# A change to a kernel

A Trainium2 kernel in raw Bass. Each change is traced through the code before it is run; then its result is given, and at the end why.

## The inputs

The reference program's inputs, by name, type and shape:

~~~text
x: float32 [8, 128, 512]
itok_B_3_7: int32 [8]
itok_Bx16_0_63: int32 [8, 16]
itok_B_207_1644: int32 [8]
L0_cond_A: float32 [8, 512, 16]
L0_cond_B: float32 [8, 16, 512]
L0_attn_weight_qkv: float32 [6144, 512]
L0_attn_weight_proj: float32 [512, 4096]
L0_cond2_Wq: float32 [4096, 512]
L0_cond2_Wk: float32 [1024, 512]
L0_cond2_Wv: float32 [1024, 512]
L0_cond2_Wo: float32 [512, 4096]
L0_cond2_q_norm_w: float32 [128]
L0_cond2_k_norm_w: float32 [128]
L0_cond2_k_cache: float32 [64, 32, 8, 128]
L0_cond2_v_cache: float32 [64, 32, 8, 128]
L0_ffn_W_base: float32 [512, 512]
L0_ffn_b_base: float32 [512]
L0_ffn_W_gate: float32 [8, 512]
L0_ffn_A: float32 [8, 16, 512]
L0_ffn_B: float32 [8, 512, 16]
~~~

## The kernel

This version passes the check below. Parts that the changes do not touch are left out, as marked.

~~~python
from contextlib import ExitStack
import numpy as np
import concourse.bass as bass
from concourse import mybir
F32 = mybir.dt.float32
F32R = mybir.dt.float32r
BF16 = mybir.dt.bfloat16
I32 = mybir.dt.int32
U32 = mybir.dt.uint32
ALU = mybir.AluOpType
ACT = mybir.ActivationFunctionType
AX = mybir.AxisListType
P = 128
N = 8
HID = 512
NC_ = HID // P
R = 16
G = 8
# ... lines 19 to 21 left out
CACHED = 512
KC = CACHED // P
# ... lines 24 to 31 left out
TILES_W = 10
# ... lines 33 to 36 left out
def block_program(nc, x, ids_adapter, table_pages, cache_len, lora_a, lora_b, w_qkv, w_proj, wq, wk, wv, wo,
# ... lines 38 to 41 left out
    with ctx:
# ... lines 43 to 92 left out
        pT_hi = at("pT_hi", [P, KC + 1, QW], F32R, 80)
        pT_lo = at("pT_lo", [P, KC + 1, QW], F32R, 90)
# ... lines 95 to 106 left out
        kraw = at("kraw", [P, 2, KC, P], F32, 188)
        vraw = at("vraw", [P, 2, KC, P], F32, 192)
        tab = at("tab", [P, 2, 4, P], F32, 196)
        mask = at("mask", [P, 2, KEYS], BF16, 200)
        v_hi = at("v_hi", [P, KC + 1, P], F32R, 202.5)
        v_lo = at("v_lo", [P, KC + 1, P], F32R, 133)
# ... lines 113 to 131 left out
        before = at("before", [P, E, E], F32, 182)
        ident = at("ident", [P, P], F32, 205)
        zl = at("zl", [P, N, R], F32, 205.5)
        SM = 206.0
# ... lines 136 to 149 left out
        idx_a = at("idx_a", [P, N * KC], I32, SM + 0.53125)
        idx_b = at("idx_b", [P, N * KC], I32, SM + 0.65625)
        slot8 = at("slot8", [P, 1], I32, SM + 0.78125)
        kvown = at("kvown", [P, 2, P], F32, SM + 0.8125)
# ... lines 154 to 168 left out
        v_rows = v_cache.rearrange("a s g d -> (a s g) d")
# ... lines 170 to 228 left out
        vg_in = [sem(f"vg_in{i}") for i in range(2)]
        init3 = sem("init3")
        t_full = sem("t_full")
# ... lines 232 to 255 left out
        vs_hi = sem("vs_hi")
        vs_lo = sem("vs_lo")
# ... lines 258 to 291 left out
        PRO = HG + 2
        def groups_of(n, last):
            if last:
                w = [f"L{i}" for i in range(7) if i // 2 + 1 == n] + [f"Y{i}" for i in range(2) if N - 2 + i == n]
            else:
                w = [f"W{W_FIRST[n] + i}" for i in range(W_COUNT[n])] if W_COUNT[n] else []
            nxt = not (last and n == N - 1)
            return w + ["K"] * nxt + ["D0", "D1", "D2"] + ["q"] * nxt + ["D3", "DS"]
        PER_G = sum(len(groups_of(n, False)) for n in range(N))
        assert PER_G % 2 == 0
        def t_index(n, name, last):
            i = sum(len(groups_of(m, last)) for m in range(n)) + groups_of(n, last).index(name)
            return i, (PRO + i) % 2
# ... lines 305 to 321 left out
        def t_freed(i, name):
            kind, j = name[0], int(name[1])
            if kind == "W":
# ... lines 325 to 343 left out
        def hi_lo_target(name, g, kpar1, lo):
# ... lines 345 to 351 left out
            if name == "DS":
                return pT[:, KC, :], HID
            if name[0] == "D":
                h = int(name[1])
                return pT[:, 0:KC, h * P:(h + 1) * P], HID
# ... lines 357 to 364 left out
        def wait_alone(eng, s, value):
            eng.wait_ge(s, value)
            eng.sem_inc(waits_alone, 1)
        block = ctx.enter_context(nc.Block())
        @block.sync
        def _(sp):
            sp.dma_start(id_sb[:], ids_adapter.rearrange("(o n) -> o n", o=1)).then_inc(id_in, 16)
            for n in range(0, N, 2):
                sp.dma_start(xin[:, n:n + 2, :], x[n:n + 2].rearrange("n b i -> b n i")).then_inc(x_in[n // 2], 16)
            def load_w(g):
                sp.dma_start(wraw[g % 2][:], w_qkv[g * 6 * P:(g + 1) * 6 * P, :].rearrange("(t p) o -> p t o", p=P)
                             ).then_inc(wq_in[g % 2], 16)
            def load_wp(g):
                sp.dma_start(wpraw[g % 2][:], w_proj[:, g * QW:(g + 1) * QW].rearrange("(t p) e -> p t e", p=P)
                             ).then_inc(wp_in[g % 2], 16)
            load_w(0)
            load_wp(0)
            sp.wait_ge(id_in, 16)
            for n in range(N):
                a_id = sp.value_load(id_sb[0:1, n:n + 1], min_val=0, max_val=7)
                sp.dma_start(aall[:, n, :, :].rearrange("p j r -> p (j r)"),
                             lora_a[bass.ds(a_id, 1), :, :].rearrange("a (p j) r -> (a p) (j r)", j=NC_)
                             ).then_inc(lora_in, 16)
            load_w(1)
            load_wp(1)
            def load_tables(n, par):
                sp.dma_start(tab[:, par, :, :].rearrange("p a d -> p (a d)"), tab_d[n]).then_inc(tab_in[par], 16)
                sp.dma_start(mask[:, par, 0:CACHED], mask_d[n]).then_inc(tab_in[par], 16)
            def load_wtile(g, t, slot):
                if t < HG:
                    src = wq[bass.ds(g * QW + t * P, P), :]
                elif t == HG:
                    src = wk[bass.ds(g * P, P), :]
                elif t == HG + 1:
                    src = wv[bass.ds(g * P, P), :]
                else:
                    src = wo[(t - 6) * P:(t - 5) * P, bass.ds(g * QW, QW)]
                sp.dma_start(wtile[:, slot, :], src).then_inc(wt_in[slot], 16)
            def scatter(g, h):
                sp.wait_ge(fo_lo, HG * g + h + 1)
                for tp in range(4):
                    sp.dma_start(fv[g % 2][2 * R * h:2 * R * h + 2 * R, tp, :, :].rearrange("p a m -> p (a m)"
                                                                                          ).bitcast(F32),
                                 st[2 * R * tp:2 * R * tp + 2 * R, h, :, :].rearrange("p a m -> p (a m)").bitcast(F32)
                                 ).then_inc(fv_in[g % 2], 16)
            for g in range(G):
                if g == 0:
                    sp.wait_ge(tb, TB_ALL)
                    for n in range(N):
                        sp.dma_start(tab_d[n], tabs[:, n, :, :].rearrange("p a d -> p (a d)")).then_inc(tab_out, 16)
                        sp.dma_start(mask_d[n], maskall[:, n, :]).then_inc(tab_out, 16)
                for h in range(HG):
                    scatter(g, h)
                if g + 2 < G:
                    load_w(g + 2)
                    load_wp(g + 2)
                if g == G - 2:
                    sp.dma_start(wraw[0][:, 0:HG, :], wq[0:QW, :].rearrange("(t p) i -> p t i", p=P)
                                 ).then_inc(w0_in, 16)
                    sp.dma_start(wraw[0][:, HG, :], wk[0:P, :]).then_inc(w0_in, 16)
                    sp.dma_start(wraw[0][:, HG + 1, :], wv[0:P, :]).then_inc(w0_in, 16)
                    sp.dma_start(wpraw[0][:], wo[:, 0:QW].rearrange("(t p) e -> p t e", p=P)).then_inc(w0_in, 16)
                if g == 1:
                    sp.wait_ge(tab_out, 32 * N)
                    load_tables(0, 0)
                    load_tables(1, 1)
            for s in range(N):
                sp.wait_ge(out2_done, N * (G - 1) + s + 1)
                sp.dma_start(x2_d[s], xin[:, s, :]).then_inc(x2_out[s % 2], 16)
# ... lines 434 to 440 stand in the diff
                for name in groups_of(n, last):
                    if name[0] == "W" and int(name[1:]) + 2 < TILES_W:
# ... lines 443 to 448 stand in the diff
            for g in range(G - 1):
# ... lines 450 to 456 stand in the diff
                    sp.dma_start(earaw[:], ex_a.rearrange("e r i -> (e r) i")).then_inc(lw_in, 16)
                    sp.dma_start(gateraw[:], w_gate).then_inc(lw_in, 16)
                    for e in range(E):
                        sp.dma_start(ebraw[:, e, :, :].rearrange("p j r -> p (j r)"),
                                     ex_b[e].rearrange("(p j) r -> p (j r)", j=NC_)).then_inc(lw_in, 16)
# ... lines 462 to 467 stand in the diff
            for n in range(2):
                sp.dma_start(x2r[:, n, :], x2_d[n]).then_inc(x2r_in[n], 16)
            for n in range(N):
                sp.wait_ge(fin_done, n + 1)
                sp.dma_start(out[n], fin[:, n % 2, :]).then_inc(fin_out[n % 2], 16)
                if n + 2 < N:
                    sp.dma_start(x2r[:, n % 2, :], x2_d[n + 2]).then_inc(x2r_in[n % 2], 16)
            for i in range(2):
                sp.wait_ge(fin_out[i], 16 * (N // 2))
        @block.gpsimd
        def _(pool):
            pool.memset(ident[:], 0.0).then_inc(ident_ok, 1)
            pool.wait_ge(ident_ok, 1)
            pool.affine_select(out=ident[:], in_=ident[:], compare_op=ALU.not_equal, fill=1.0, base=0,
                               pattern=[[-1, P]], channel_multiplier=1).then_inc(ident_ok, 1)
            pool.wait_ge(adapt_in, 32)
            pool.tensor_scalar(rows_b[:], adapt[:], float(R), None, ALU.mult).then_inc(row_ok, 1)
            pool.wait_ge(row_ok, 1)
            pool.tensor_tensor(rows_b[:], rows_b[:], row16[:], ALU.add).then_inc(row_ok, 1)
            pool.wait_ge(row_ok, 2)
            pool.indirect_dma_start(bsel[:, :], None, b_rows,
                                    bass.IndirectOffsetOnAxis(rows_b[:, 0:1].bitcast(U32), 0)).then_inc(bsel_in, 16)
            pool.memset(blockmask[:], 1.0).then_inc(bmask_ok, 1)
            pool.iota(tok[:], pattern=[[0, 1]], base=0, channel_multiplier=1,
                      allow_small_or_imprecise_dtypes=True).then_inc(iota_ok, 1)
            pool.iota(keyidx[:], pattern=[[1, CACHED]], base=0, channel_multiplier=0,
                      allow_small_or_imprecise_dtypes=True).then_inc(iota_ok, 1)
            pool.iota(slot8[:], pattern=[[0, 1]], base=0, channel_multiplier=8).then_inc(iota_ok, 1)
            pool.wait_ge(bmask_ok, 1)
            pool.affine_select(out=blockmask[:], in_=blockmask[:], compare_op=ALU.is_ge, fill=0.0, base=0,
                               pattern=[[-R, N]], channel_multiplier=1).then_inc(bmask_ok, 1)
            pool.wait_ge(bmask_ok, 2)
            pool.affine_select(out=blockmask[:], in_=blockmask[:], compare_op=ALU.is_ge, fill=0.0, base=R - 1,
                               pattern=[[R, N]], channel_multiplier=-1).then_inc(bmask_ok, 1)
            pool.memset(halfs[:], -0.5).then_inc(iota_ok, 1)
            pool.memset(mask[:, :, CACHED:KEYS], 0.0).then_inc(iota_ok, 1)
            pool.wait_ge(bsel_in, 16)
            pool.wait_ge(pages_in, 16)
            pool.wait_ge(iota_ok, 5)
            for q in range(4):
                rows = slice(PAGE * q, PAGE * q + PAGE)
                pool.tensor_scalar(idx_a[rows, :], pages[rows, :].rearrange("p (m q) -> p m q", q=4)[:, :, q],
                                   float(PAGE * G), float(-PAGE * G * q), ALU.mult, ALU.add).then_inc(idx_ok, 1)
# ... lines 511 to 518 stand in the diff
                                            ).then_inc(arrived[par], 16)
            def z_products(g, s):
                if s == 0:
                    pool.wait_ge(prob, 4 * (g + 1))
                    if g == 0:
                        pool.wait_ge(tab_out, 32 * N)
                        pool.wait_ge(zl_done, 1)
                    else:
                        pool.wait_ge(zt_full, 5 * g)
                for tp in range(s // 2 + 1):
                    pr = pairs_p[:, s, tp, :, :].unsqueeze(3).broadcast_to([P, HG, 2, R])
                    zz = zl[:, 2 * tp:2 * tp + 2, :].unsqueeze(1).broadcast_to([P, HG, 2, R])
                    out = z[:, Z_FIRST[s] + tp, :].rearrange("p (h t r) -> p h t r", h=HG, r=R)
                    ins = pool.tensor_tensor(out, pr, zz, ALU.mult)
                ins.then_inc(z_done, 1)
            for g in range(G):
                for s in range(N):
                    z_products(g, s)
                if g in (3, 4):
# ... lines 538 to 549 stand in the diff
                wait_alone(pool, st_pool, J * 3 + 2)
# ... lines 551 to 557 stand in the diff
                more = not (last and n >= N - 2)
                if n == 0 and not last:
                    pool.tensor_scalar(idx_b[:], idx_a[:], 1.0, None, ALU.add).then_inc(ix_ok, 1)
                    wait_alone(pool, ix_ok, g * 2 + 1)
                idx = idx_a if n < N - 2 else idx_b
                if more:
                    wait_alone(pool, t_full, g * PER_G + PRO + sum(len(groups_of(m, last)) for m in range(n)))
                    gather(k_rows, kraw, kg_in, idx, (n + 2) % N, par)
                wait_alone(pool, vg_in[par], (g * 4 + n // 2 + 1) * 64)
                wait_alone(pool, pv_full, J + 1)
                pool.tensor_copy(v_hi[:, 0:KC, :], vraw[:, par, :, :]).then_inc(vc_hi, 1)
# ... lines 569 to 579 stand in the diff
                    pool.tensor_copy(idx_a[:], idx_b[:]).then_inc(ix_ok, 1)
                    wait_alone(pool, ix_ok, g * 2 + 2)
                    wait_alone(pool, kg_in[1], (g * 4 + 5) * 64)
                    wait_alone(pool, vg_in[1], (g * 4 + 5) * 64)
                    wait_alone(pool, kg_in[0], (g * 4 + 5) * 64)
                    wait_alone(pool, vg_in[0], (g * 4 + 5) * 64)
            for g in range(G - 1):
                for n in range(N):
# ... lines 588 to 594 stand in the diff
            pool.wait_ge(akv_full, N * G)
            pool.memset(before[:], 1.0).then_inc(bias_ok, 1)
            pool.wait_ge(bias_ok, 1)
            pool.affine_select(out=before[:], in_=before[:], compare_op=ALU.is_gt, fill=0.0, base=0,
                               pattern=[[1, E], [-1, E]], channel_multiplier=0).then_inc(bias_ok, 1)
            pool.wait_ge(bias_in, 16)
            for n in range(N):
                pool.wait_ge(x2r_in[n % 2], 16 * (n // 2 + 1))
                pool.tensor_tensor(x2r[:, n % 2, :], x2r[:, n % 2, :], bias_b[:], ALU.add).then_inc(x2b, 1)
        def mm3(pe, o, l_hi, l_lo, r_hi, r_lo, start, stop):
            pe.matmul(o, l_hi, r_lo, start=start, stop=False)
            pe.matmul(o, l_lo, r_hi, start=False, stop=False)
            return pe.matmul(o, l_hi, r_hi, start=False, stop=stop)
        @block.tensor
        def _(pe):
            pe.wait_ge(ident_ok, 2)
            for n in range(N):
                pe.wait_ge(x_in[n // 2], 16)
                if n >= 2:
                    pe.wait_ge(xt_act, n - 1)
                for c in range(NC_):
                    mm = pe.transpose(ps_t[n % 2][:, c * P:(c + 1) * P], xin[:, n, c * P:(c + 1) * P], ident[:])
                mm.then_inc(xt_full, 1)
            def ring(i, name, srcs):
                pos = t_pos(i, name)
                if pos >= 2:
                    freed, count = t_freed(*T_RING[pos - 2])
                    pe.wait_ge(freed, count)
                for c, src in enumerate(srcs):
                    mm = pe.transpose(ps_t[pos % 2][:, c * P:(c + 1) * P], src, ident[:])
                return mm
            def w_group(g, t):
                if t == 0:
                    pe.wait_ge(wq_in[g % 2], 16 * (g // 2 + 1))
                raw = wraw[g % 2][:, t, :].rearrange("p (o j) -> p o j", j=NC_)
                ring(g, f"W{t}", [raw[:, :, j] for j in range(NC_)]).then_inc(w_full, 1)
            def p_group(g, h):
                if h == 0:
                    pe.wait_ge(wp_in[g % 2], 16 * (g // 2 + 1))
                ring(g, f"P{h}", [wpraw[g % 2][:, ot, h * P:(h + 1) * P] for ot in range(NC_)]).then_inc(p_full, 1)
            def z_group(i, j):
                g = i - 1
                pe.wait_ge(z_done, N * g + Z_OF[4 * j + 3] + 1)
                ring(i, f"Z{j}", [z[:, 4 * j + c, :] for c in range(4)]).then_inc(zt_full, 1)
            def c_group(t):
                if t == 0:
                    pe.wait_ge(w0_in, 64)
                ring(G, f"C{t}", [wraw[0][:, t, c * P:(c + 1) * P] for c in range(NC_)]).then_inc(w0_full, 1)
            def fold(g, t):
                pe.wait_ge(w_done, 6 * g + t + 1)
                if g >= 1 and t == 0:
                    pe.wait_ge(fo_lo, HG * (g - 1) + 3)
                if g >= 1 and t == 4:
                    pe.wait_ge(fo_lo, HG * g)
# ... lines 649 to 790 left out
            def transposed(idx, bank, outs_ins):
                pe.wait_ge(t_lo, idx + 1)
                for o, i in outs_ins:
                    mm = pe.transpose(ps_t[bank][:, o * P:(o + 1) * P], i, ident[:])
                return mm.then_inc(t_full, 1)
            def w_tile(idx, bank, t, arrivals):
                pe.wait_ge(wt_in[t % 2], arrivals)
                transposed(idx, bank, [(c, wtile[:, t % 2, c * P:(c + 1) * P]) for c in range(NC_)])
            def k_group(idx, bank, g, n):
                pe.wait_ge(kg_in[n % 2], (g * 4 + n // 2 + 1) * 64)
                transposed(idx, bank, [(c, kraw[:, n % 2, c, :]) for c in range(KC)])
# ... lines 802 to 858 left out
            def values(cs, own_group, last_head_group):
                for c in cs:
                    if c == 0:
                        pe.wait_ge(t_lo, last_head_group + 1 + 2)
                    if c == KC:
                        pe.wait_ge(t_lo, own_group + 1 + 2)
                    mm = mm3(pe, ps_o[:, :], v_hi[:, c, :], v_lo[:, c, :], pT_hi[:, c, :], pT_lo[:, c, :],
                             c == 0, c == KC)
                if cs[-1] == KC:
# ... lines 868 to 875 left out
            def late_group(i, bank, t):
# ... lines 877 to 880 left out
                elif t == 4:
                    transposed(i, bank, [(c, earaw[:, c * P:(c + 1) * P]) for c in range(NC_)])
                elif t == 5:
                    pe.wait_ge(t_lo, i + 1)
                    for c in range(NC_):
                        mm = pe.transpose(ps_t[bank][:, c * P:c * P + E], gateraw[:, c * P:(c + 1) * P],
                                          ident[0:E, 0:E])
                    mm.then_inc(t_full, 1)
                else:
                    pe.wait_ge(eb_ok, 1)
                    transposed(i, bank, [(j, ebj[:, j, :, :].rearrange("p e r -> p (e r)")) for j in range(NC_)])
            def step(g, n, first, last):
                J = g * N + n
                base = g * PER_G + PRO
                par = n % 2
                names = groups_of(n, last)
                first = first and n == 0
                nxt = not (last and n == N - 1)
                n1 = (n + 1) % N
                wpar1 = (g + (n == N - 1)) % 2
                wpar0 = (g + (n == 0)) % 2
                start = base + t_index(n, names[0], last)[0]
                def idx(name):
                    i, bank = t_index(n, name, last)
                    return base + i, bank
                def scores(h, halves=(0, 1)):
                    s, q = ps_s[h % 2], slice(h * P, (h + 1) * P)
                    if 0 in halves:
                        pe.wait_ge(s_read, J * 4 + h + 1)
                        mm3(pe, s[:, 0:HALF], qT_hi[:, q], qT_lo[:, q], kT_hi[:, par, 0:HALF],
                            kT_lo[:, par, 0:HALF], True, True)
                    if 1 in halves:
                        if h == 0:
                            pe.wait_ge(kt_lo, J + 1)
                        mm3(pe, s[:, HID:HID + HALF], qT_hi[:, q], qT_lo[:, q], kT_hi[:, par, HALF:KEYS],
                            kT_lo[:, par, HALF:KEYS], True, True).then_inc(s_full, 1)
                def probs_group(h):
                    pe.wait_ge(p_dve if h < 2 else p_act, J * 2 + h % 2 + 1)
                    transposed(*idx(f"D{h}"), [(c, sm[:, h, c * P:(c + 1) * P]) for c in range(KC)])
                pe.wait_ge(t_lo, start + (2 if first else 0))
                scores(0, [0])
                scores(1, [0])
                scores(0, [1])
                scores(1, [1])
                for name in names:
                    if name[0] == "L":
                        late_group(*idx(name), int(name[1:]))
                    if name[0] == "Y":
                        m = int(name[1:])
                        pe.wait_ge(f_done, N * (G - 1) + m + 2)
                        transposed(*idx(name), [(c, y[:, m, c * P:(c + 1) * P]) for c in range(NC_)])
                    if name[0] == "W":
                        t = int(name[1:])
                        w_tile(*idx(name), t, g * (16 * TILES_W // 2) + 16 * (t // 2 + 1))
# ... lines 935 to 940 stand in the diff
                    pe.wait_ge(rq_done, J + 1)
                    pe.wait_ge(sqq_done, (J + 1) * HG + 1)
                    if n == N - 1:
                        pe.wait_ge(t_lo, base + t_index(6, "W9", last)[0] + 1 + 2)
                    project_q(n1, wpar1, [0, 1])
                probs_group(0)
                scores(2)
                if nxt:
                    project_q(n1, wpar1, [2, 3])
                probs_group(1)
                scores(3)
                if not nxt:
                    pe.wait_ge(sqq_done, G * N * HG + 1)
                    base_product(0)
                    pe.wait_ge(s_read, G * N * HG + 2)
                    gate(0)
                if not first:
                    pe.wait_ge(o_lo, J)
                if nxt:
                    pe.wait_ge(vs_lo, J + 1)
                    project_kv(n1, wpar1)
                probs_group(2)
                if not first:
                    if nxt:
                        pe.wait_ge(kv_copied, J + 2)
                    out_proj(wpar0, [0])
                if nxt:
                    pe.wait_ge(rq_done, J + 2)
                    transposed(*idx("q"), [(h, rope_a[:, h, :]) for h in range(HG)])
                if not first:
                    out_proj(wpar0, [1])
                    out_proj(wpar0, [2])
                probs_group(3)
                if not first:
                    out_proj(wpar0, [3])
                if nxt:
                    pe.wait_ge(s_read, J * 4 + 4 + 2)
                    own_k(J + 1)
                transposed(*idx("DS"), [(h, sm[:, h, CACHED:KEYS]) for h in range(HG)])
            def y_transposes(n):
                pe.wait_ge(f_done, N * (G - 1) + n + 2)
                if n < 4:
                    pe.wait_ge(t_lo, END + n - 1)
                else:
                    pe.wait_ge(yt_done, n - 3)
                for c in range(NC_):
                    mm = pe.transpose(yt_bank(n)[:, c * P:(c + 1) * P], y[:, n, c * P:(c + 1) * P], ident[:])
                mm.then_inc(yt_full, 1)
            def yt_ready(n):
                if n < 2:
                    pe.wait_ge(t_lo, (G - 1) * PER_G + PRO + sum(len(groups_of(m, True)) for m in range(N - 2 + n)) + 1
                               + 2)
                else:
                    pe.wait_ge(yt_done, n - 1)
            def gate(n):
                yt_ready(n)
                if n >= 2:
                    pe.wait_ge(ht_done, n - 1)
                for c in range(NC_):
                    mm = mm3(pe, ps_b[:, (n % 2) * HID:(n % 2) * HID + P + E], x2T_hi[:, c, n, :],
                             x2T_lo[:, c, n, :], gaT_hi[:, c, :], gaT_lo[:, c, :], c == 0, c == NC_ - 1)
                mm.then_inc(g_full, 1)
            def base_product(n):
                yt_ready(n)
                if n >= 3:
                    pe.wait_ge(fin_done, n - 2)
                for c in range(NC_):
                    mm = mm3(pe, base_bank(n), x2T_hi[:, c, n, :],
                             x2T_lo[:, c, n, :], wbT_hi[:, c, :], wbT_lo[:, c, :], c == 0, False)
            def hw_transpose(n):
                pe.wait_ge(hw_done, n + 1)
                pe.transpose(hw_bank(n), hw[:, n % 2, :, :].rearrange("p e r -> p (e r)"), ident[:]
                             ).then_inc(ht_full, 1)
            def experts(n):
                pe.wait_ge(ht_done, n + 1)
                pe.matmul(base_bank(n), hwT[:, n % 2, :], ebT[:, :], start=False, stop=True).then_inc(d_full, 1)
            for n in range(N):
                step(0, n, True, False)
            for g in range(1, G - 1):
                for n in range(N):
                    step(g, n, False, False)
            for n in range(N):
                step(G - 1, n, False, True)
            y_transposes(2)
            base_product(1)
            gate(1)
            pe.wait_ge(f_done, G * N)
            pe.wait_ge(vc_lo, G * N)
            values(range(KC + 1), END - 1, END - 2)
            hw_transpose(0)
            y_transposes(3)
            gate(2)
            experts(0)
            base_product(2)
            pe.wait_ge(o_lo, G * N)
            out_proj((G - 1) % 2, range(HG))
            hw_transpose(1)
            y_transposes(4)
            gate(3)
            experts(1)
            for n in range(4, N):
                hw_transpose(n - 2)
                if n + 1 < N:
                    y_transposes(n + 1)
                gate(n)
                base_product(n - 1)
                experts(n - 2)
            hw_transpose(N - 2)
            base_product(N - 1)
            experts(N - 2)
            hw_transpose(N - 1)
            experts(N - 1)
        @block.scalar
        def _(act):
            act.dma_start(adapt[:], ids_adapter.rearrange("(n o) -> n o", o=1).unsqueeze(1).broadcast_to([N, R, 1])
                          ).then_inc(adapt_in, 16)
            act.dma_start(row16[:], row_d).then_inc(adapt_in, 16)
            act.dma_start(len_i[:], cache_len.rearrange("(o n) -> o n", o=1).broadcast_to([P, N])).then_inc(small_in, 16)
            act.dma_start(freqs[:], freq_d.broadcast_to([P, 64])).then_inc(small_in, 16)
            act.dma_start(qn_b[:], q_norm.rearrange("(o d) -> o d", o=1).broadcast_to([P, P])).then_inc(small_in, 16)
            act.dma_start(kn_b[:], k_norm.rearrange("(o d) -> o d", o=1).broadcast_to([P, P])).then_inc(small_in, 16)
            act.dma_start(pages[:], table_pages.rearrange("(o n) k -> o (n k)", o=1).broadcast_to([P, N * 16])
                          ).then_inc(pages_in, 16)
            for n in range(N):
                act.wait_ge(xt_full, n + 1)
                act.activation(xT[:, :, n, :], ps_t[n % 2][:, :].rearrange("p (c b) -> p c b", c=NC_), ACT.Copy
                               ).then_inc(xt_act, 1)
            def ring(i, name):
                return ps_t[t_pos(i, name) % 2]
            def w_copy(g, t):
                act.wait_ge(w_full, 6 * g + t + 1)
                act.activation(wT[:, t, :, :], ring(g, f"W{t}")[:, :].rearrange("p (c b) -> p c b", c=NC_), ACT.Copy
                               ).then_inc(w_done, 1)
            def p_copy(g, h):
                act.wait_ge(p_full, HG * g + h + 1)
                act.activation(wpT_hi[:, h, :], ring(g, f"P{h}")[:, :], ACT.Copy).then_inc(p_hi, 1)
            def z_copy(i, j):
                act.wait_ge(zt_full, 5 * (i - 1) + j + 1)
                if i == 1 and j == 0:
                    act.wait_ge(sin_ok, 2)
                    act.wait_ge(tb, TB_ALL)
                act.activation(zT_hi[:, 4 * j:4 * j + 4, :].rearrange("p k m -> p (k m)"), ring(i, f"Z{j}")[:, :],
                               ACT.Copy).then_inc(zt_hi, 1)
            def c_copy(t):
                act.wait_ge(w0_full, t + 1)
# ... lines 1086 to 1154 left out
            def copy_hi(idx, bank, dst, width=HID):
                act.wait_ge(t_full, idx + 1)
# ... lines 1157 to 1160 left out
            def copy_kv(J):
                act.wait_ge(akv_full, J + 1)
                act.activation(kvown[:, :, :].rearrange("p a d -> p (a d)"), ps_o[:, 0:2 * P], ACT.Copy
                               ).then_inc(kv_copied, 1)
            def square_k(J, par):
                act.wait_ge(kv_copied, J + 1)
                act.activation(rope_b[:, HG, :], kvown[:, 0, :], ACT.Square, accum_out=ss[:, par, HG:HG + 1]
# ... lines 1168 to 1198 left out
            def late_copy(idx, bank, i):
                act.wait_ge(t_full, idx + 1)
# ... lines 1201 to 1206 left out
            def step(g, n, first, last):
                first = first and n == 0
                J = g * N + n
                base = g * PER_G + PRO
                names = groups_of(n, last)
                nxt = not (last and n == N - 1)
                kpar1 = 1 - n % 2
                def group(name):
                    i, bank = t_index(n, name, last)
                    if name[0] == "L":
                        late_copy(base + i, bank, int(name[1:]))
                        return
                    dst, width = hi_lo_target(name, g, kpar1, 0)
                    copy_hi(base + i, bank, dst, width)
# ... lines 1221 to 1224 left out
                def own_v_hi():
                    act.wait_ge(kv_copied, J + 1)
                    act.wait_ge(pv_full, J + 1)
                    act.activation(v_hi[:, KC, :], kvown[:, 1, :], ACT.Copy).then_inc(vs_hi, 1)
# ... lines 1229 to 1264 left out
            for n in range(N):
                step(0, n, True, False)
            for g in range(1, G - 1):
                for n in range(N):
                    step(g, n, False, False)
            for n in range(N):
                step(G - 1, n, False, True)
# ... lines 1272 to 1302 left out
        def _(dve):
# ... lines 1304 to 1388 left out
            def soft_max(g):
# ... lines 1390 to 1395 left out
                dve.tensor_tensor(soft_rows(), sc, rmax[:, :].unsqueeze(2).broadcast_to([P, N * HG, N]), ALU.subtract
# ... lines 1397 to 1409 left out
            def p_low(g, h):
                dve.wait_ge(p_hi, HG * g + h + 1)
                dve.tensor_tensor(wpT_lo[:, h, :], ring(g, f"P{h}")[:, :], wpT_hi[:, h, :].bitcast(F32), ALU.subtract
                                  ).then_inc(p_lo, 1)
            def z_low(i, j):
                dve.wait_ge(zt_hi, 5 * (i - 1) + j + 1)
                hi = zT_hi[:, 4 * j:4 * j + 4, :].rearrange("p k m -> p (k m)")
                dve.tensor_tensor(zT_lo[:, 4 * j:4 * j + 4, :].rearrange("p k m -> p (k m)"), ring(i, f"Z{j}")[:, :],
                                  hi.bitcast(F32), ALU.subtract).then_inc(zt_lo, 1)
            def c_low(t):
                dve.wait_ge(w0_hi, t + 1)
                dve.tensor_tensor(w_dst(wa_lo, wo_lo, 0, t),
                                  ring(G, f"C{t}")[:, :].rearrange("p (c m) -> p c m", c=NC_),
                                  w_dst(wa_hi, wo_hi, 0, t).bitcast(F32), ALU.subtract).then_inc(w0_lo, 1)
            def fold_low(g):
                dve.wait_ge(fvs_hi_ok, g + 1)
                dve.tensor_tensor(fvs_lo[:, :], ps_a[:, 5 * P:6 * P], fvs_hi[:, :].bitcast(F32), ALU.subtract
                                  ).then_inc(fvs_ok, 1)
            def out_low(g, h):
# ... lines 1429 to 1431 left out
                dve.tensor_tensor(st[:, h, 1, :], f_bank(h), st[:, h, 0, :].bitcast(F32), ALU.subtract
# ... lines 1433 to 1439 left out
            def x2_low(s):
                dve.wait_ge(x2t_hi, s + 1)
                dve.tensor_tensor(x2T_lo[:, :, s, :], f_bank(s).rearrange("p (c b) -> p c b", c=NC_),
                                  x2T_hi[:, :, s, :].bitcast(F32), ALU.subtract).then_inc(x2t_lo, 1)
# ... lines 1444 to 1528 left out
            def copy_lo(idx, bank, hi, lo, width=HID):
                dve.wait_ge(t_hi, idx + 1)
# ... lines 1531 to 1533 left out
                dve.tensor_tensor(lo, src, hi.bitcast(F32), ALU.subtract).then_inc(t_lo, 1)
# ... lines 1535 to 1551 left out
            def own_k_lo(J, par):
                dve.wait_ge(kt_hi, J + 1)
                dve.tensor_tensor(kT_lo[:, par, CACHED:KEYS], ps_k, kT_hi[:, par, CACHED:KEYS].bitcast(F32),
                                  ALU.subtract).then_inc(kt_lo, 1)
            def rope_k(J, par):
                k = kvown[:, 0, :]
# ... lines 1558 to 1597 left out
            def output_lo(count):
                dve.wait_ge(o_hi, count)
                dve.tensor_tensor(oT_lo[:, :, :].rearrange("p h m -> p (h m)"), ps_o[:, :],
                                  oT_hi[:, :, :].rearrange("p h m -> p (h m)").bitcast(F32), ALU.subtract
# ... lines 1602 to 1604 left out
                if new and m == 0:
                    for i in range(2):
                        dve.wait_ge(x2_out[i], 16 * (N // 2))
                if new:
                    dve.tensor_copy(y[:, m, :], ps_o[:, :]).then_inc(f_done, 1)
                else:
                    dve.tensor_tensor(y[:, m, :], ps_o[:, :], y[:, m, :], ALU.add).then_inc(f_done, 1)
            def step(g, n, first, last):
                J = g * N + n
                base = g * PER_G + PRO
                par = n % 2
                names = groups_of(n, last)
                nxt = not (last and n == N - 1)
                w = [m for m in names if m[0] in "WLY"]
                def group(name):
                    i, bank = t_index(n, name, last)
                    if name[0] == "L":
                        dve.wait_ge(t_hi, base + i + 1)
                        if name == "L6":
                            dve.sem_inc(t_lo, 1)
                        else:
                            lo, src = late_parts(bank, int(name[1:]), 1)
                            hi, _ = late_parts(bank, int(name[1:]), 0)
                            dve.tensor_tensor(lo, src, hi.bitcast(F32), ALU.subtract).then_inc(t_lo, 1)
                        return
                    hi, width = hi_lo_target(name, g, 1 - par, 0)
                    lo, _ = hi_lo_target(name, g, 1 - par, 1)
                    copy_lo(base + i, bank, hi, lo, width)
                def least(h):
                    wait_alone(dve, s_full, J * 4 + h + 1)
                    if h == 0:
                        wait_alone(dve, st_done, J + 1)
                        wait_alone(dve, tab_in[par], (g * 4 + n // 2 + 1) * 32)
                    halves = ps_s[h % 2][:, :].rearrange("p (b k) -> p b k", b=2)[:, :, 0:HALF]
                    dve.tensor_tensor_reduce(out=sm[:, h, :].rearrange("p (b k) -> p b k", b=2), in0=halves,
                                             in1=mask[:, par, :].rearrange("p (b k) -> p b k", b=2),
                                             scale=qs[:, par, h:h + 1], scalar=3.0e38, op0=ALU.add, op1=ALU.min,
                                             accum_out=mn[:, h:h + 1]).then_inc(s_read, 1)
                def reciprocal(h):
                    dve.wait_ge(e_done, J * 4 + h + 1)
                    dve.reciprocal(rd[:, h:h + 1], den[:, h:h + 1]).then_inc(r_done, 1)
                def normalise(h):
                    reciprocal(h)
                    dve.wait_ge(r_done, J * 4 + h + 1)
                    dve.tensor_scalar(sm[:, h, :], sm[:, h, :], rd[:, h:h + 1], None, ALU.mult).then_inc(p_dve, 1)
                if first and n == 3:
                    dve.wait_ge(init3, 1)
                least(0)
                least(1)
                if w:
                    group(w[0])
                normalise(0)
                normalise(1)
                if len(w) > 1:
# ... lines 1659 to 1667 stand in the diff
                least(2)
                tab_g[:] = [g + (n == N - 1), (n + 1) % N]
                if nxt:
                    rope_q_parts(J + 1, 1 - par)
                reciprocal(2)
                if nxt:
                    rope_q_half(1 - par, 1)
                least(3)
                group("D1")
                if nxt:
                    rope_q(J + 1)
                reciprocal(3)
                group("D2")
                if nxt:
                    rope_k(J + 1, 1 - par)
                    group("q")
                group("D3")
                if nxt:
                    own_k_lo(J + 1, 1 - par)
                if not (first and n < 1):
                    add_output(J, (n - 1) % N, first)
                group("DS")
                if first and n == 2:
                    dve.memset(y[:, N - 1, :], 0.0).then_inc(init3, 1)
            for n in range(N):
                step(0, n, True, False)
            for g in range(1, G - 1):
                for n in range(N):
                    step(g, n, False, False)
            for n in range(N):
                step(G - 1, n, False, True)
            def y_low(n):
                dve.wait_ge(yt_hi, n - 1)
                dve.tensor_tensor(x2T_lo[:, :, n, :], yt_bank(n)[:, :].rearrange("p (c m) -> p c m", c=NC_),
                                  x2T_hi[:, :, n, :].bitcast(F32), ALU.subtract).then_inc(yt_done, 1)
            RT = 11
            def route(n):
                i = n % 2
                g_ps = ps_b[:, i * HID:i * HID + P + E]
                e, p, sel, keep, wgt = (routes[:, i, m, :] for m in range(5))
                neg_max, total, inv, s2 = (route1[:, i, m:m + 1] for m in range(4))
                gt, eq = pairs[:, i, 0, :, :], pairs[:, i, 1, :, :]
                c = [n * RT]
                def after_last():
                    dve.wait_ge(rt, c[0])
                def chained(ins):
                    c[0] += 1
                    ins.then_inc(rt, 1)
                dve.wait_ge(g_full, n + 1)
                dve.tensor_reduce(neg_max, g_ps[:, P:P + E], AX.X, ALU.max, negate=True).then_inc(gm, 1)
                dve.wait_ge(ge, n + 1)
                chained(dve.reciprocal(inv, total))
                after_last()
                chained(dve.tensor_scalar(p, e, inv, None, ALU.mult))
# ... lines 1722 to 1796 left out
~~~

## The check

Each version is built for the chip and then run in the instruction-level simulator with its race detector on. The run must end, and the outputs must be finite and agree with the reference within bounds. A version can fail by a data race, a semaphore race, a deadlock, NaN or inf, wrong values, a read of memory that it has not written, or a refusal by the build. The simulator fills memory that was never written with NaN and refuses most reads of bytes that still belong to an earlier tile. The race detector takes semaphore waits and drains, with what follows from them, as order. Queue order serves between TensorE's matmuls and transposes, except in the row-tile case below; on another engine it does not order a compute instruction's write after an earlier compute instruction's read, whatever the distance. It also counts as data races, when nothing orders them, two engines on one PSUM bank and 32-partition quadrant, reads included; two matmuls from different row tiles of one tiling mode into one bank and quadrant; and two Pool instructions in which different Q7 cores both read or both write the same 16 partitions, the cores being counted from each operand's start partition. A wait on an engine's compute instruction covers its earlier compute instructions. Most reads of SBUF or PSUM bytes last written under another tensor's name are refused, padding included.

## Change 1, to the kernel above

~~~diff
--- before.py
+++ after.py
@@ -434,7 +434,7 @@
             def step(g, n, last):
                 J = g * N + n
                 base = g * PER_G + PRO
-                if not last and n == 0:
+                if g == 0 and n == 0:
                     wait_alone(sp, t_full, base)
                     load_wtile(g + 1, 0, 0)
                     load_wtile(g + 1, 1, 1)
@@ -443,6 +443,10 @@
                         t = int(name[1:])
                         wait_alone(sp, t_full, base + t_index(n, name, last)[0] + 1)
                         load_wtile(g + 1, t + 2, t % 2)
+                    elif name[0] == "W" and g + 2 < G:
+                        t = int(name[1:])
+                        wait_alone(sp, t_full, base + t_index(n, name, last)[0] + 1)
+                        load_wtile(g + 2, t + 2 - TILES_W, t % 2)
                 if not (last and n >= N - 2):
                     wait_alone(sp, s_read, J * 4 + 4 + 2)
                     load_tables((n + 2) % N, n % 2)
@@ -450,7 +454,6 @@
                 for n in range(N):
                     step(g, n, False)
             for n in range(N):
-                step(G - 1, n, True)
                 if n == 0:
                     sp.wait_ge(akv_full, N * (G - 1))
                     sp.dma_start(wbraw[:], w_base.rearrange("(t p) i -> p t i", p=P)).then_inc(lw_in, 16)
@@ -462,6 +465,7 @@
                     sp.wait_ge(f_full, N * (G - 1))
                     sp.dma_start(bias_b[:], b_base.rearrange("(o i) -> o i", o=1).broadcast_to([P, HID])
                                  ).then_inc(bias_in, 16)
+                step(G - 1, n, True)
             for i in range(2):
                 sp.wait_ge(x2_out[i], 16 * (N // 2))
             sp.wait_ge(akv_full, N * G)
@@ -511,8 +515,8 @@
             pool.wait_ge(idx_ok, 4)
             pool.tensor_tensor(idx_a[:], idx_a[:], slot8[:].broadcast_to([P, N * KC]), ALU.add).then_inc(idx_ok, 1)
             pool.wait_ge(idx_ok, 5)
-            def gather(rows_d, raw, arrived, idx, n, par):
-                for c in range(KC):
+            def gather(rows_d, raw, arrived, idx, n, par, chunks=range(KC)):
+                for c in chunks:
                     k = n * KC + c
                     pool.indirect_dma_start(raw[:, par, c, :], None, rows_d,
                                             bass.IndirectOffsetOnAxis(idx[:, k:k + 1].bitcast(U32), 0)
@@ -538,12 +542,13 @@
                     gather(k_rows, kraw, kg_in, idx_a, g - 3, g - 3)
                 if g in (5, 6):
                     gather(v_rows, vraw, vg_in, idx_a, g - 5, g - 5)
-            def stats(J, par):
+            def stats_k(J, par):
                 wait_alone(pool, sq_done, J + 1)
                 pool.tensor_scalar(ms[:, par, HG:], ss[:, par, HG:], 1.0 / P, EPS_RMS, ALU.mult, ALU.add
                                    ).then_inc(st_pool, 1)
                 wait_alone(pool, st_pool, J * 3 + 1)
                 pool.tensor_tensor(rs[:, par, HG:], ms[:, par, HG:], halfs[:, HG:], ALU.pow).then_inc(rms_k, 1)
+            def stats_q(J, par):
                 wait_alone(pool, sqq_done, (J + 1) * HG + 1)
                 pool.tensor_scalar(ms[:, par, 0:HG], ss[:, par, 0:HG], 1.0 / P, EPS_RMS, ALU.mult, ALU.add
                                    ).then_inc(st_pool, 1)
@@ -551,7 +556,8 @@
                 pool.tensor_tensor(rs[:, par, 0:HG], ms[:, par, 0:HG], halfs[:, 0:HG], ALU.pow).then_inc(st_pool, 1)
                 wait_alone(pool, st_pool, J * 3 + 3)
                 pool.tensor_scalar(qs[:, par, :], rs[:, par, 0:HG], -SCALE, None, ALU.mult).then_inc(st_done, 1)
-            stats(0, 0)
+            stats_k(0, 0)
+            stats_q(0, 0)
             def step(g, n, last):
                 J = g * N + n
                 par = n % 2
@@ -569,11 +575,18 @@
                 wait_alone(pool, vc_hi, J + 1)
                 pool.tensor_tensor(v_lo[:, 0:KC, :], vraw[:, par, :, :], v_hi[:, 0:KC, :].bitcast(F32),
                                    ALU.subtract).then_inc(vc_lo, 1)
+                wait_alone(pool, vs_hi, J + 1)
+                pool.tensor_tensor(v_lo[:, KC, :], kvown[:, 1, :], v_hi[:, KC, :].bitcast(F32), ALU.subtract
+                                   ).then_inc(vs_lo, 1)
                 if more:
                     wait_alone(pool, vc_lo, J + 1)
-                    gather(v_rows, vraw, vg_in, idx, (n + 2) % N, par)
+                    gather(v_rows, vraw, vg_in, idx, (n + 2) % N, par, range(KC - 1))
                 if not (last and n == N - 1):
-                    stats(J + 1, 1 - par)
+                    stats_k(J + 1, 1 - par)
+                if more:
+                    gather(v_rows, vraw, vg_in, idx, (n + 2) % N, par, range(KC - 1, KC))
+                if not (last and n == N - 1):
+                    stats_q(J + 1, 1 - par)
                 if n == N - 1 and not last:
                     wait_alone(pool, kg_in[1], (g * 4 + 4) * 64)
                     wait_alone(pool, vg_in[1], (g * 4 + 4) * 64)
@@ -588,7 +601,7 @@
                     step(g, n, False)
             for n in range(N):
                 step(G - 1, n, True)
-                if n == 0:
+                if n == 2:
                     pool.wait_ge(lw_in, 16 * LATE_DMAS)
                     pool.tensor_copy(ebj[:, :, :, :], ebraw[:, :, :, :].rearrange("p e j r -> p j e r")
                                      ).then_inc(eb_ok, 1)
@@ -935,6 +948,7 @@
                 if not first:
                     pe.wait_ge(f_done, J)
                     pe.wait_ge(vc_lo, J)
+                    pe.wait_ge(vs_lo, J)
                     values(range(KC + 1), start - 1, start - 2)
                 if nxt:
                     k_group(*idx("K"), g + (n == N - 1), n1)
@@ -1659,9 +1673,6 @@
                     group(w[1])
                 if not (first and n < 1):
                     output_lo(J)
-                dve.wait_ge(vs_hi, J + 1)
-                dve.tensor_tensor(v_lo[:, KC, :], kvown[:, 1, :], v_hi[:, KC, :].bitcast(F32), ALU.subtract
-                                  ).then_inc(vs_lo, 1)
                 if nxt:
                     group("K")
                 group("D0")
~~~

### Trace

1. The hunks, in order.
 - Sync `step`: the first-tile `load_wtile` pair is limited to `g == 0`. An `elif` on tiles W8 and W9 loads tiles 0 and 1 of group `g + 2` into `wtile` slots 0 and 1 (`wt_in`).
 - Sync last group: `step(G - 1, n, True)` moves below the late weight and bias loads.
 - Pool `gather`: gains a `chunks` argument.
 - Pool `stats`: splits into `stats_k` and `stats_q`.
 - Pool `step`: gains the `v_lo[:, KC, :]` subtraction, which reads `kvown` and `v_hi` and increments `vs_lo`. The V gather is split into chunks 0..2 and chunk 3 (`vg_in`).
 - Pool: the `ebj` copy moves from n = 0 to n = 2.
 - TensorE `step`: gains `pe.wait_ge(vs_lo, J)` before `values`.
 - Vector `step`: loses its `vs_hi` wait and the own-value subtraction.

2. Weight tiles. Group 0 of sync loads tiles 0 and 1 of group 1, then t = 0..7 load tiles 2..9. After W8 of group g is transposed (`t_full` at its index + 1), tile 0 of group g+2 goes into slot 0, and after W9 tile 1 goes into slot 1. Each slot gets five loads of 16 per group, so TensorE's threshold `g * 80 + 16 * (t // 2 + 1)` asks group 1's W0 for 96, which is the sixth load of slot 0. At g = 5 the new arm loads for group 7; at g = 6, `g + 2 < G` is false and no load is left over. Each overwrite follows the `t_full` of the slot's reader. The counts agree.

3. Sync's moved late loads. Can waiting for `akv_full` 56 before the table load of step 56 stall? With one projection per sequence, the 56th comes from TensorE step 54, whose tables and weights sync has already issued. The tables for steps 56 and 57 were issued in sync steps (6,6) and (6,7). TensorE can therefore run step 56 whatever sync is doing. The bias wait on `f_full` 56 also concerns outputs up to about that step, whose tables are out. Its enclosing condition is not printed in full, and neither are the addresses of `wbraw`, `earaw` and the other late buffers, so an overlay cannot be judged here. No cycle appears in the printed lines.

4. Split gather and statistics. Chunk 3 now follows `stats_k(J + 1)`. That function waits for `sq_done` J+2, which follows Activation's `square_k`, which needs `kv_copied` and hence TensorE's `project_kv` in step J. `project_kv` waits for `vs_lo` J+1, and Pool increments that above `stats_k`. There is no cycle. `vg_in` still receives 4 × 16 = 64 per step, and `(g * 4 + n // 2 + 1) * 64` still counts all four chunks. Both pieces follow `vc_lo` J+1, so `vraw` is no longer being read. `st_pool` keeps three increments per J in the same order: J*3+1 in `stats_k`, J*3+2 and J*3+3 in `stats_q`.

5. `idx_a` is overwritten at n = 7. Chunk 3 of n = 5 uses `idx_a`, and its arrival is the fourth 64 of `vg_in[1]`, for which `(g * 4 + 4) * 64` waits. The n = 4 V chunks in slot 0 are covered by step 6's own `vg_in[0]` wait. This closes.

6. The `ebj` copy at n = 2. L6 belongs to n = 4 because 6 // 2 + 1 = 4. TensorE waits for `eb_ok` there, and Pool reaches the copy after step (7,2), whose waits depend on TensorE only up to step 58 and its statistics. No stall is visible.

7. The own-value subtraction on Pool, operands first. `kvown`, `v_hi` and `v_lo` are SBUF tensors, so Pool may touch them. `wait_alone(pool, vs_hi, J + 1)` orders the read after Activation's `v_hi[:, KC, :]`, and Activation had waited for `kv_copied` J+1 before it. Overwriting `v_lo[:, KC, :]` needs the earlier `values` to be finished; `pv_full` J+1 is waited for higher up in the same Pool step.

8. What did the Vector increment of `vs_lo` carry besides the subtraction? `project_kv` in step J waits for `vs_lo` J+1 and leads to new contents in `ps_o` and `kvown`. Vector's `output_lo(J)` read of `ps_o` is covered by `pe.wait_ge(o_lo, J)` just above. Vector's `rope_k` read of `kvown[:, 0, :]` in step J-1 precedes the DS group of that step, and TensorE opens step J with `pe.wait_ge(t_lo, start + ...)`, which covers it. Both orders survive.

9. Readers of `v_lo[:, KC, :]`. In step J, `values(range(KC + 1), start - 1, start - 2)` consumes sequence J-1 after `f_done` J, `vc_lo` J and the new `vs_lo` J. At J = 1 this asks for `vs_lo` 1, Pool's first; at J = 63 it asks for 63. These are ordered.

10. One `values` call lies outside `step`. After the last step TensorE runs `y_transposes(2)`, `base_product(1)`, `gate(1)`, then `pe.wait_ge(f_done, G * N)`, `pe.wait_ge(vc_lo, G * N)` and `values(range(KC + 1), END - 1, END - 2)`. It reads `v_lo[:, KC, :]` of J = 63. Is Pool's 64th `vs_lo` waited for anywhere before that?
 - `vc_lo` 64 is incremented by the subtraction on chunks 0..3, which Pool issues before the own-value subtraction. It covers earlier work, not the later instruction.
 - `project_kv` would wait for `vs_lo` 64, but at (7,7) `nxt` is false and the call is skipped. The wait inside step 63 asks only for 63.
 - Inside `values`, the waits before chunk KC are on `t_lo`. Those are Vector increments; in the earlier code the Vector subtraction preceded D0 and DS on its queue, so `t_lo` covered it. That instruction is gone from Vector, and so is Vector's `vs_hi` wait.
 - `f_done` is Vector's too, and the printed part of `add_output` shows no Pool wait.

11. Could a roundabout chain cover it? In Vector step 63, `least` waits for `st_done` 64, which Pool's `stats_q(63)` produced in step 62, too early. After the last subtraction Pool does only the tail: `akv_full`, `before`, the bias additions. Besides the `f_done` and `vc_lo` waits for `G * N` named in step 10, TensorE's waits between step 63 and the final `values` are `f_done` and `t_lo` through `y_transposes(2)` and `yt_ready(1)`; `fin_done` and `ht_done` enter for later n. The unprinted part of `values` follows the matmuls. So Pool's write for J = 63 and TensorE's read of `v_lo[:, KC, :]` have no order. The Trainium skill's architecture page says engines run in parallel and synchronise only through semaphores, so relative timing gives none.

12. Forecast. Sync's reordered loads, the gather split and the statistics hold in the printed lines, and no earlier deadlock appears. The final `values` reads the own-value low part with no wait for `vs_lo` 64, on every schedule, and the race detector should report it whether or not the data happen to have arrived. A data race on `v_lo` is expected.

Verdict before the run: it fails with a data race (chance of passing: 4 in 100).

### Result

The version failed with a data race.

~~~text
RaceCondition: Single-core race (core 0)
READ(v_lo_117) without proper synchronization with prior op WRITE(v_lo_117) which is Pool instruction #1222, but this READ is only synchronized with Pool instructions through #1221.
Prior Instruction I-4783 :  PL TensorTensor out=[dt.float32r@v_lo_117_set+512:[[640, 128], [1, 128]]] in=[dt.float32@kvown_157_set+128:[[256, 128], [1, 128]], dt.float32@v_hi_116_set+512:[[640, 128], [1, 128]]] op=AluOpType.subtract  update:S[vs_lo]++1
Current Instruction I-15998 :  PE Matmult out=[dt.float32@ps_o_set:[[512, 128], [1, 512]]] in=[dt.float32r@pT_hi_98_set+2048:[[2560, 128], [1, 512]], dt.float32r@v_lo_117_set+512:[[640, 128], [1, 128]]] start_tensor_calc=False stop_tensor_calc=False tile_size=(128, 128) tile_position=(0, 0) 
~~~

## Trying a fix

Step 10 found it: I-4783, Pool #1222, is the 64th own-value subtraction, and I-15998 is the tail `values` reading chunk KC (+512), ordered only through Pool #1221. The repair must supply `vs_lo` `G * N` on TensorE before that call; no other printed `values` call lacks it.

~~~diff
--- before.py
+++ after.py
@@ -1041,4 +1041,5 @@
             pe.wait_ge(f_done, G * N)
             pe.wait_ge(vc_lo, G * N)
+            pe.wait_ge(vs_lo, G * N)
             values(range(KC + 1), END - 1, END - 2)
             hw_transpose(0)
~~~

Pool increments `vs_lo` once per step, so `G * N` = 64 is exactly the last subtraction, and every chunk-KC matmul of the tail follows it. That subtraction needs `vs_hi` 64, whose printed waits, `kv_copied` and `pv_full`, concern work TensorE issues before the tail, so no cycle is visible. What remains is a fault hidden behind this one, in the late loads or unprinted overlays; since the reported read comes late in the kernel, that risk looks small. Chance of passing: 91 in 100.

The patched version passed the check.

The run confirms that the added wait removes the race and brings no deadlock; the patched version was not run on a chip. The patch cures the fault with the one count needed, gives up no part of the change, and the printed code shows no other place to mend. The forecast that `pv_full` "concern[s] work TensorE issues before the tail" guessed at left-out lines, since its increment is not printed; nor is that of `akv_full`, which stands behind `kv_copied`.

## Why change 1 failed

The rule is the check's: a read of what another engine wrote needs order from semaphore waits or drains, direct or by what follows from them, and a wait on an engine's compute instruction covers that engine's earlier compute instructions, not its later ones.

In the passing kernel the subtraction stood on Vector ahead of the D0 and DS groups, so the `t_lo` wait at `c == KC`, with `own_group` `END - 1`, covered it.

A chip is exposed too: the Trainium skill's architecture page says unsynchronised concurrent access to the same memory is a real hazard. Whether stale data would be read: not run.

The trace in hindsight. The forecast was right. Step 10 decided it, and step 11, which looked for roundabout chains and found none, holds.

Step 8 concludes rightly about `rope_k`, but DS is not the link. `t_lo` stands at i + 3 after group i, as the `+ 1 + 2` in `values` shows, so outside the very first step the opening wait for `start` reaches only q of the step before, not DS. `rope_k` stands ahead of q on Vector, so the order still holds.

The pass of the patched version settles, for the simulator, the open doubts of steps 3 and 6 about deadlock and late-buffer overlay. Step 3 is false in saying that the condition around the bias wait is not printed in full: the listing and the diff join at lines 450 to 467, and the wait stands in `if n == 0:`. Step 3 rested on left-out addresses, step 7 on where `pv_full` is incremented, and step 10 on the unprinted part of `add_output`.

To carry over. When an instruction moves to another engine, list every reader of its output, including calls after the loop, and check that order from the new engine reaches each, by a wait for the count which that reader needs or through other waits; a wait on the old engine's later work covers it only if that engine's own waits cover the moved instruction, directly or by what follows from them.
